# A change to a kernel

A Trainium2 kernel in raw Bass for eight cores. Each change is traced through the code before it is run; then its result is given, and at the end why.

## The inputs

From the reference program:

~~~python
kernel_name = 'mk_cond_seq_d1_seqx_r2_6d04ed'
~~~

The reference program's inputs, by name, type and shape, before any split over the cores:

~~~text
x: float32 [16, 512, 512]
cond_1024: float32 [16, 512]
L0_cond_ln1_w: float32 [512]
L0_cond_ln1_b: float32 [512]
L0_cond_ln2_w: float32 [512]
L0_cond_ln2_b: float32 [512]
L0_cond_wq: float32 [512, 512]
L0_cond_bq: float32 [512]
L0_cond_wk: float32 [512, 512]
L0_cond_bk: float32 [512]
L0_cond_wv: float32 [512, 512]
L0_cond_bv: float32 [512]
L0_cond_wo: float32 [512, 512]
L0_cond_bo: float32 [512]
L0_cond_wt_attn: float32 [512, 1024]
L0_cond_bt_attn: float32 [1024]
L0_cond_wt_ffn: float32 [512, 1024]
L0_cond_bt_ffn: float32 [1024]
L0_cond_w1: float32 [512, 2048]
L0_cond_b1: float32 [2048]
L0_cond_w2: float32 [2048, 512]
L0_cond_b2: float32 [512]
~~~

## The kernel

This version passes the check below. Parts that the changes do not touch are left out, as marked.

~~~python
from contextlib import ExitStack
import concourse.bass as bass
from concourse import mybir
ALU = mybir.AluOpType
ACT = mybir.ActivationFunctionType
AX = mybir.AxisListType
F32 = mybir.dt.float32
F32R = mybir.dt.float32r
P = 128
HI, LO = 0, 1
PASSES = [(HI, HI), (HI, LO), (LO, HI)]
Q_LO, Q_HI, K_HI, K_LO = range(4)
STACK_PARTS = [slice(Q_HI, K_HI + 1), slice(Q_LO, K_HI + 1, 2), slice(Q_HI, K_LO + 1, 2)]
EPS = 1e-5
DMA = 16
VECS = ("ln1_w", "ln1_b", "ln2_w", "ln2_b", "bq", "bk", "bv", "bt_attn", "bt_ffn", "b1")
def r(ap):
    return ap.bitcast(F32R)
def wait(eng, sem, value):
    if value > 0:
        eng.wait_ge(sem, value)
def conditioned_layer(nc, x, condT_in, vecs, wq, wk, wv, wo, bo, wt_attn, wt_ffn, w1, w2, b2, out):
    NB, T, D = x.shape
    KF = w1.shape[0]
    HD = 32
    NH = D // HD
    TT = T // P
    KD = D // P
    HG = P // HD
    NG = NH // HG
    RING = 8
    SUB = 4
    VW = 2 * HD + 1
    HALF = D // 2
# ... lines 35 to 43 left out
    def at(name, shape, offset):
        return nc.alloc_sbuf_tensor_at(name, shape, F32, offset=offset)
# ... lines 46 to 50 left out
    def sb(name, shape):
        n = 4
        for s in shape[1:]:
            n *= s
        return at(name, shape, take(n))
# ... lines 56 to 61 stand in the diff
    minus_half = sb("minus_half", [P, TT])
    stats = sb("stats", [P, TT, 6])
    mean_var = sb("mean_var", [P, TT, 2])
    neg_mean = sb("neg_mean", [P, TT])
    var_eps = sb("var_eps", [P, TT])
    rstd = sb("rstd", [P, TT])
    xz = sb("xz", [P, TT, D])
    xt = sb("xt", [P, T])
# ... lines 70 to 75 stand in the diff
    W_BYTES, FRING, RAW = 2 * KD * D * 4, 5, 4
    AHEAD = 3
    assert FRING == AHEAD + 2
    qkv_place = take(3 * W_BYTES)
    w_at = {n: at(f"w_{n}", [P, 2, KD, D], qkv_place + i * W_BYTES) for i, n in enumerate("kqv")}
    w_at["o"] = w_o
    w1_ring = at("w1_ring", [P, FRING, 2, KD, P], qkv_place)
    w2_ring = at("w2_ring", [P, FRING, 2, D], qkv_place + FRING * 2 * D * 4)
    raw = at("raw", [P, RAW, D], qkv_place + 2 * FRING * 2 * D * 4)
    assert 2 * FRING * 2 * D * 4 + RAW * D * 4 <= 3 * W_BYTES
    TILE = T * 4
    p_place, pf_place, halves_place, attnT_place = take(8 * TILE), take(4 * TILE), take(4 * TILE), take(8 * TILE)
    p_hi = at("p_hi", [P, 4, T], p_place)
    p_lo = at("p_lo", [P, 4, T], p_place + 4 * TILE)
    p_full = at("p_full", [P, 4, T], pf_place)
# ... lines 91 to 106 stand in the diff
    head_ones = sb("head_ones", [P, P])
# ... lines 108 to 113 stand in the diff
    zrows = staging
    lnT, fnT = [attnT, xnT], [xnT, attnT]
    hid, hid_full = p_hi, p_full
    with ExitStack() as whole:
        def sem(name):
            return whole.enter_context(nc.semaphore(name))
        st_pair, s_pair = (whole.enter_context(nc.psum_tensor(f"{name}_pair", [P, 2, 512], F32)) for name in ("st", "s"))
        ps = [pair[:, e, :] for pair in (st_pair, s_pair) for e in range(2)]
# ... lines 122 to 133 stand in the diff
        moments_done, rstd_done, z_done = sem("moments_done"), sem("rstd_done"), sem("z_done")
        x_turned, xt_copied, xn_hi, xn_lo = sem("x_turned"), sem("xt_copied"), sem("xn_hi"), sem("xn_lo")
        qk_ready, qk_hi, qk_lo = sem("qk_ready"), sem("qk_hi"), sem("qk_lo")
        stack_landed = [sem(f"stack_landed{i}") for i in range(RING)]
        v_ready, v_hi, v_lo = sem("v_ready"), sem("v_hi"), sem("v_lo")
        o_ready = sem("o_ready")
        s_ready, max_done = sem("s_ready"), sem("max_done")
        neg_turned, neg_copied = sem("neg_turned"), sem("neg_copied")
        neg_landed = [sem(f"neg_landed{i}") for i in range(2)]
        st_ready, exp_done, av_done = sem("st_ready"), sem("exp_done"), sem("av_done")
        split_dve, split_pool = sem("split_dve"), sem("split_pool")
        u_copied, halves_added, normed = sem("u_copied"), sem("halves_added"), sem("normed")
        halves_landed = [sem(f"halves_landed{i}") for i in range(2)]
        sum_landed = [sem(f"sum_landed{i}") for i in range(2)]
        recip_full, recip_hi, recip_done = sem("recip_full"), sem("recip_hi"), sem("recip_done")
        recip_row_landed, recip_spread = sem("recip_row_landed"), sem("recip_spread")
        head_ones_step = sem("head_ones_step")
        attn_hi, attn_lo = sem("attn_hi"), sem("attn_lo")
        resid_landed, resid_ready, res_done = sem("resid_landed"), sem("resid_ready"), sem("res_done")
        fstats_done, fmv_done, fmoments_done = sem("fstats_done"), sem("fmv_done"), sem("fmoments_done")
        frstd_done, fz_done, f_turned = sem("frstd_done"), sem("fz_done"), sem("f_turned")
        ft_copied, fn_hi, fn_lo, b2_added = sem("ft_copied"), sem("fn_hi"), sem("fn_lo"), sem("b2_added")
        fw_landed = [sem(f"fw_landed{i}") for i in range(RAW)]
# ... lines 157 to 164 stand in the diff
                 ("k", 0, 3, whole_slot(3)), ("q", 0, 3, whole_slot(4)), ("v", 0, 3, whole_slot(5)),
                 ("o", -1, 0, [24, 25, 27]), ("o", -1, 1, [28, 30, 31]), ("o", -1, 2, [33, 34, 36]),
                 ("o", -1, 3, [37, 38, 40]), ("k", 1, 0, whole_slot(9)), ("q", 1, 0, whole_slot(10)),
# ... lines 168 to 174 stand in the diff
                return SPREAD[i]
            return FIRST.get((kind, n), slots) if b == -1 else slots
# ... lines 177 to 183 stand in the diff
                return 18
            return unit_slots(b, i)[-1] + 1
        TURNS = sorted([(36 if t == 8 else SUB * t + 1, "neg", (t + 2) // NH, (t + 2) % NH // 2) for t in range(0, NH, 2)]
                       + [(23, "x", 1, 0), (27, "x", 1, 1), (30, "x", 1, 2), (34, "x", 1, 3)]
                       + [(50, "f", -1, 0), (51, "f", -1, 1), (53, "f", -1, 2), (54, "f", -1, 3)]
                       + [(32, "recip", 0, 0), (46, "recip", 0, 1), (62, "recip", 0, 2), (14, "recip", -1, 3)])
        ATTN_AT = [{37: (0, 0), 51: (0, 1)}, {3: (-1, 2), 18: (-1, 3), 47: (0, 0), 54: (0, 1)}]
# ... lines 191 to 202 stand in the diff
        FW_SPLIT_AT = {52: 0, 57: 2, 58: 1, 60: 3, 62: 4}
        FIRST_ORDER = [0, 2, 1, 3, 4, 5]
# ... lines 205 to 208 left out
        O_STEP = {4 + n: n for n in range(TT)}
        RES_STEP = {5 + n: n for n in range(TT)}
# ... lines 211 to 220 stand in the diff
        RESID_AT = {4: 0, 6: 1, 8: 2, 10: 3}
        MOMENTS2_AT, ROWS2_AT = 44, [47, 47, 48, 48]
        UNMAXED = NH * NB - 4
        def halves_for(bb, g):
# ... lines 225 to 230 stand in the diff
            return n % SUB in POOL_KT[n // 64]
        def tile_split(eng, n):
# ... lines 233 to 239 left out
        def bank_freed(b, i):
            freed = {"k": qk_lo, "q": qk_lo, "v": v_lo, "o": res_done}
# ... lines 242 to 286 left out
        def out_projection(pe, bank, n, part):
            for m in range(4 * part, 4 * part + 4):
                g, j = m // 3, m % 3
                a, c = PASSES[j]
                last = pe.matmul(bank[:], r(attnT[:, a, g, n * P:(n + 1) * P]), r(w_o[:, c, g, :]),
# ... lines 292 to 301 left out
        with nc.Block() as block:
            @block.tensor
            def _(pe):
# ... lines 305 to 320 stand in the diff
                    if part == 0:
# ... lines 322 to 325 left out
                    if kind in "qk":
                        if kind == "k" and n == 0:
                            wait(pe, xn_lo, KD * bb + part + 1)
                        for j, (a, c) in enumerate(PASSES):
                            last = pe.matmul(bank[:], r(w_at[kind][:, a, part, n * P:(n + 1) * P]),
# ... lines 331 to 334 left out
                    elif kind == "v":
                        half, tile = n // 2, 2 * (n % 2) + part // 2
                        o = bank[:, (part // 2) * HALF:(part // 2 + 1) * HALF]
                        for k in (2 * (part % 2), 2 * (part % 2) + 1):
                            for j, (a, c) in enumerate(PASSES):
                                last = pe.matmul(o, r(lnT[bb][:, a, k, tile * P:(tile + 1) * P]),
                                                 r(w_at["v"][:, c, k, half * HALF:(half + 1) * HALF]),
                                                 start=(k == 0 and j == 0), stop=(k == KD - 1 and j == 2))
                        if part == 3:
                            last.then_inc(v_ready, 1)
                    else:
                        if n == 0 and part == 0:
                            wait(pe, attn_lo, NG * (bb + 1))
                        last = out_projection(pe, bank, n, part)
                        if part == 2:
                            last.then_inc(o_ready, 1)
                def attend(b, live, tau):
                    rel, h, kt = lagging(tau, 3)
                    if rel in live:
# ... lines 354 to 360 stand in the diff
                            if last_heads:
# ... lines 362 to 368 left out
                def up(i, parts=range(KD)):
# ... lines 370 to 377 left out
                    for k in parts:
                        if c == 0:
                            wait(pe, fn_lo, KD * b + k + 1)
                        for j, (a, d) in enumerate(PASSES):
                            last = pe.matmul(HB[i % 2][:], r(w1_ring[:, i % FRING, a, k, :]), r(fnT[b][:, d, k, :]),
# ... lines 383 to 389 left out
                def one_pass(b, live):
# ... lines 391 to 393 left out
                    for tau in range(64):
# ... lines 395 to 403 left out
                        if rel in live and tau % 2 == 0:
# ... lines 405 to 407 left out
                            for e in range(2):
                                pe.matmul(S[e][:], r(stack[0:96, 0, h % RING, (s + e) * P:(s + e + 1) * P]),
                                          r(stack[0:96, 1, h % RING, :]), start=True, stop=True).then_inc(s_ready, 1)
                        if s == 2:
                            attend(b, live, tau)
                        for i, (_, rel, _, _) in enumerate(UNITS):
                            for part, slot in enumerate(unit_slots(b, i)):
                                if slot == tau and rel in live:
                                    project(b, i, part)
                        for i, (when, kind, rel, n) in enumerate(TURNS):
                            if when != tau or rel not in live or (kind == "x" and b == -1):
                                continue
# ... lines 420 to 431 stand in the diff
                                bank = f_bank(n) if kind == "f" else TR
                                if bank is TR:
# ... lines 434 to 436 left out
                                    wait(pe, ft_copied, n - 1)
# ... lines 438 to 448 stand in the diff
                            up(*UP_AT[tau])
# ... lines 450 to 468 stand in the diff
                    wait(pe, hid_lo, i + 1)
# ... lines 470 to 474 left out
                    for q in range(TT):
                        if c == 0 and b:
                            wait(pe, acc_read, TT * (b - 1) + q + 1)
                        for j, (a, d) in enumerate(PASSES):
                            last = pe.matmul(ACC[q][:], r(hid[:, 2 * (i % 2) + a, q * P:(q + 1) * P]),
# ... lines 480 to 485 left out
                for i in range(STEPS + 1):
# ... lines 487 to 498 left out
                    if i in O_STEP:
# ... lines 500 to 504 left out
                        for part in range(3):
                            last = out_projection(pe, TB[n % 2], n, part)
                        last.then_inc(o_ready, 1)
                    if i in TURN_STEP:
# ... lines 509 to 513 left out
                        for q in range(TT):
                            last = pe.transpose(TB[f % 2][:, q * P:(q + 1) * P], zrows[:, q, f * P:(f + 1) * P], ident[:])
                        last.then_inc(f_turned, 1)
            @block.scalar
            def _(act):
                def round_weight(n, h):
                    hi, _, words = w_piece(n, h)
                    act.wait_ge(w_landed[n, h], DMA)
                    act.activation(r(hi), words, ACT.Copy).then_inc(w_hi_done, 1)
                def round_fw(j):
                    hi, _, words = fw_piece(j)
# ... lines 525 to 528 left out
                        downs(act, j // 2 - FRING + 1)
# ... lines 530 to 540 stand in the diff
                    if kind in "qk":
# ... lines 542 to 550 stand in the diff
                        wait(act, av_done, 64 * bb - 32 if n < 2 else 64 * bb)
                        k, h = 2 * (n % 2), 8 * (n // 2)
                        act.activation(r(v_op[:, k:k + 2, h:h + 8, 0:HD]),
                                       bank[:].rearrange("p (k h e) -> p k h e", k=2, h=8), ACT.Copy).then_inc(v_hi, 1)
                def copy_u(bb, h):
                    wait(act, av_done, 64 * bb + SUB * h + 4)
                    wait(act, halves_landed[h % 2], 2 * DMA * (8 * bb + h // 2))
                    wait(act, sum_landed[h % 2], DMA * (8 * bb + h // 2))
                    act.activation(u_sb[:, h % 2, :], u_bank(NH * bb + h)[0:VW, :], ACT.Copy).then_inc(u_copied, 1)
                def attention_hi(bb, g):
# ... lines 561 to 565 left out
                    act.activation(r(attnT[:, HI, g, :]), halves_for(bb, g)[:, 0, :], ACT.Identity,
                                   bias=vec[:, col["bv"] + g:col["bv"] + g + 1]).then_inc(attn_hi, 1)
                def modulate_second(b, f, bank):
                    wait(act, f_turned, KD * b + f + 1)
                    wait(act, st_ready, 64 * NB - 16)
                    act.activation(f_mod[:, f, :], bank[:], ACT.Identity, bias=mod[:, 1, 1, f, b:b + 1],
                                   scale=mod[:, 1, 0, f, b:b + 1]).then_inc(ft_copied, 1)
                def one_pass(b, live):
                    if b == 0:
                        act.wait_ge(w_lo_done, len(W_PIECES))
                    for tau in range(64):
                        t, s = tau // SUB, tau % SUB
                        for when, kind, rel, n in TURNS:
# ... lines 579 to 585 left out
                            elif kind == "x" and b >= 0:
                                wait(act, x_turned, KD * bb + n + 1)
                                wait(act, xn_lo, KD * bb + n)
                                act.activation(xt[:], TR[:], ACT.Identity, bias=mod[:, 0, 1, n, bb:bb + 1],
                                               scale=mod[:, 0, 0, n, bb:bb + 1]).then_inc(xt_copied, 1)
                        for when, kind, rel, f in TURNS:
                            if kind == "f" and when + F_LAG == tau and rel in live:
                                if f == 0:
                                    act.wait_ge(mod_done, 2)
                                modulate_second(b + rel, f, f_bank(f))
                        if 0 in live:
# ... lines 597 to 599 left out
                            act.activation(r(p_hi[:, tau % 4, :]), ST[tau % 2][:], ACT.Exp, scale=SCALE)
# ... lines 601 to 603 left out
                                copy_u(b + rel, h)
# ... lines 605 to 612 stand in the diff
                            if evacuated_at(b, i) == tau and rel in live and kind != "o":
# ... lines 614 to 617 left out
                def modulate_first(f):
# ... lines 619 to 629 stand in the diff
                modulate_first(2)
                modulate_first(3)
                passes(one_pass)
                for i in range(STEPS):
# ... lines 634 to 637 left out
                    if i < 2:
                        tile_split(act, 64 * NB - SUB + i)
                    act.activation(hid_full[:, i % 2, :], HB[i % 2][:], ACT.Gelu,
                                   bias=vec[:, col["b1"] + i % KF:col["b1"] + i % KF + 1]).then_inc(gelu_done, 1)
# ... lines 642 to 645 left out
                    if i + AHEAD < STEPS:
                        round_fw(2 * (i + AHEAD))
# ... lines 648 to 669 stand in the diff
                    dve.tensor_tensor(r(lo), words, hi, ALU.subtract).then_inc(fw_lo, 1)
                def split_first_fw(j):
                    hi, lo, words = fw_piece(j)
                    dve.wait_ge(fw_landed[j % RAW], DMA * (j // RAW + 1))
                    dve.tensor_copy(r(hi), words).then_inc(fw_hi_first, 1)
                    dve.wait_ge(fw_hi_first, FIRST_ORDER.index(j) + 1)
                    dve.tensor_tensor(r(lo), words, hi, ALU.subtract).then_inc(fw_lo_first, 1)
                def split_turned(hi_done, lo_done, to, b, f, tile):
                    dve.tensor_copy(r(to[:, HI, f, :]), tile[:]).then_inc(hi_done, 1)
                    wait(dve, hi_done, KD * b + f + 1)
                    dve.tensor_tensor(r(to[:, LO, f, :]), tile[:], to[:, HI, f, :], ALU.subtract).then_inc(lo_done, 1)
# ... lines 681 to 693 left out
                def evacuate(b, i):
                    kind, rel, n, _ = UNITS[i]
                    bank, bb = G[i % 2], b + rel
# ... lines 697 to 704 stand in the diff
                        dve.tensor_tensor(r(v_op[:, k:k + 2, h:h + 8, HD:2 * HD]),
                                          bank[:].rearrange("p (k h e) -> p k h e", k=2, h=8),
                                          v_op[:, k:k + 2, h:h + 8, 0:HD], ALU.subtract).then_inc(v_lo, 1)
                    else:
                        residual(bb, n, bank)
                def split_probabilities(b, live, tau):
                    rel, h, kt = lagging(tau, 1)
                    n = 64 * (b + rel) + SUB * h + kt
                    if rel in live and not splits_on_pool(n):
                        wait(dve, exp_done, n + 1)
                        dve.tensor_tensor(r(p_lo[:, kt, :]), p_full[:, kt, :], p_hi[:, kt, :],
                                          ALU.subtract).then_inc(split_dve, 1)
# ... lines 717 to 736 left out
                def one_pass(b, live):
                    for tau in range(64):
# ... lines 739 to 766 left out
                        for when, kind, rel, f in TURNS:
# ... lines 768 to 775 left out
                            elif kind == "f" and tau == when + F_LAG + 1:
# ... lines 777 to 780 left out
                                split_turned(fn_hi, fn_lo, fnT[bb], bb, f, f_mod[:, f, :])
# ... lines 782 to 785 left out
                            reciprocals(b + rel, g)
# ... lines 787 to 794 stand in the diff
                            if i == 0:
                                dve.wait_ge(frstd_done, 1)
                                for h in range(NH - HG, NH):
                                    wait(dve, stack_landed[h % RING], 3 * DMA * 2 * NB)
                            dve.tensor_scalar(zrows[:, i, :], res[0][:, i, :], neg_mean[:, i:i + 1], rstd[:, i:i + 1],
                                              ALU.add, ALU.mult).then_inc(fz_done, 1)
# ... lines 801 to 808 left out
                for i in range(TT):
# ... lines 810 to 819 stand in the diff
                        split_probabilities(NB, {-1}, 0)
                    if i in DONE_STEP:
                        b = DONE_STEP[i]
                        for q in range(TT):
                            wait(dve, acc_ready, TT * b + q + 1)
                            wait(dve, b2_added, TT * b + q + 1)
                            dve.tensor_tensor(res[b][:, q, :], ACC[q][:], res[b][:, q, :], ALU.add).then_inc(acc_read, 1)
# ... lines 827 to 858 left out
            def _(pool):
# ... lines 860 to 868 left out
                def normal_rows(i, rows_in, rows_out, z):
                    pool.tensor_scalar(rows_out[:, i, :], rows_in[:, i, :], neg_mean[:, i:i + 1], rstd[:, i:i + 1],
                                       ALU.add, ALU.mult).then_inc(z, 1)
                def second_rows(bb, i):
                    if i == 0:
                        for h in range(NH - HG, NH):
                            wait(pool, stack_landed[h % RING], 3 * DMA * 2 * NB)
                        wait(pool, f_turned, KD * bb)
                    normal_rows(i, res[bb], zrows, fz_done)
# ... lines 878 to 884 stand in the diff
                    pool.tensor_tensor(res[bb][:, i, :], res[bb][:, i, :], b2_b[:], ALU.add).then_inc(b2_added, 1)
                def split_probabilities(b, live, tau):
                    rel, h, kt = lagging(tau, 1)
                    n = 64 * (b + rel) + SUB * h + kt
                    if rel in live and splits_on_pool(n):
                        wait(pool, exp_done, n + 1)
                        pool.tensor_tensor(r(p_lo[:, kt, :]), p_full[:, kt, :], p_hi[:, kt, :],
                                           ALU.subtract).then_inc(split_pool, 1)
                def split_weight(n, h):
                    hi, lo, words = w_piece(n, h)
                    pool.wait_ge(w_hi_done, W_PIECES.index((n, h)) + 1)
                    pool.tensor_tensor(r(lo), words, hi, ALU.subtract).then_inc(w_lo_done, 1)
                def add_halves(bb, g):
                    for i in range(2):
# ... lines 899 to 904 stand in the diff
                                   pattern=[[-1, P]], channel_multiplier=1).then_inc(ident_done, 1)
                pool.memset(head_ones_raw[:], 0.0).then_inc(head_ones_step, 1)
                for part in range(2):
                    pool.wait_ge(head_ones_step, part + 1)
                    pool.affine_select(out=head_ones_raw[:], in_=head_ones_raw[:], compare_op=ALU.not_equal,
                                       fill=1.0, base=-ROW - HG * part, pattern=[[-1, HG], [0, HD]],
# ... lines 911 to 948 left out
            def _(sp):
                def heads_out(bb, h):
                    j, g = h % HG, h // HG
                    wait(sp, u_copied, NH * bb + h + 1)
                    wait(sp, recip_done, NG * bb + g)
                    sp.dma_start(sums[16 * j:16 * j + 16, :], u_sb[2 * HD:VW, h % 2, :]).then_inc(sum_landed[h % 2], DMA)
                    if j == 0 and (bb, g) == (NB - 1, 2):
                        wait(sp, qk_ready, 2 * KD * NB)
                        wait(sp, v_ready, 4 * NB)
                    elif j == 0:
                        wait(sp, attn_lo, NG * bb + g - 1)
# ... lines 960 to 969 stand in the diff
                    for part in range(2):
                        sp.dma_start(rows[ROW + HG * part:ROW + HG * (part + 1), 1, :],
                                     recips[:, 1 + part, :]).then_inc(recip_row_landed, DMA)
                def load_fw(j):
                    i, c = j // 2, j // 2 % KF
                    if j >= RAW:
                        fw_split(sp, j - RAW)
                    words = raw[:, j % RAW, :]
                    if j % 2 == 0:
                        sp.dma_start(words.rearrange("p (k n) -> p k n", k=KD), w1[c]).then_inc(fw_landed[j % RAW], DMA)
# ... lines 980 to 985 left out
                def one_pass(b, live):
                    for tau in range(64):
# ... lines 988 to 994 left out
                        for when, kind, rel, n in TURNS:
                            if kind == "neg" and when + 2 == tau and rel in live:
                                bb = b + rel
                                wait(sp, neg_copied, 8 * bb + n + 1)
                                h = 2 * n % RING
                                sp.dma_start(stack[96:97, 0, h:h + 2, :].rearrange("a h t -> a (h t)"), rows[ROW:ROW + 2 * TT, 0, n % 2 * P:(n % 2 + 1) * P]
                                             ).then_inc(neg_landed[n % 2], DMA)
                        for rel, h in STACK_AT[b].get(tau, ()):
                            if rel not in live:
                                continue
                            bb, g, j = b + rel, h // HG, h % HG
                            wait(sp, qk_lo, 2 * KD * bb + 2 * g + 2)
# ... lines 1007 to 1013 stand in the diff
                                heads_out(b + rel, h)
                        if tau - 1 in RECIP_AT and RECIP_AT[tau - 1][0] in live:
                            recip_rows(b + RECIP_AT[tau - 1][0], RECIP_AT[tau - 1][1])
                        if b == NB - 1 and tau in FW_LOAD_AT:
                            if FW_LOAD_AT[tau] == 0:
                                wait(sp, qk_ready, 2 * KD * NB)
                                wait(sp, v_ready, 4 * NB)
                            load_fw(FW_LOAD_AT[tau])
# ... lines 1022 to 1040 stand in the diff
                        load_fw(RAW + 3)
                        heads_out(NB - 1, NH - 2)
# ... lines 1043 to 1048 left out
                    if i == 4:
                        wait(sp, attn_lo, NG * NB)
                        sp.dma_start(res[1], x_v[1]).then_inc(resid_landed, DMA)
# ... lines 1052 to 1062 left out
def kernel(**inputs):
# ... lines 1064 to 1067 left out
    D = x.shape[2]
# ... lines 1069 to 1080 left out
    for core in range(CORES):
# ... lines 1082 to 1088 left out
~~~

## The check

Each version is built for the chip and then run in the instruction-level simulator with its race detector on. The run must end, and the outputs must be finite and agree with the reference within bounds. A version can fail by a data race, a semaphore race, a deadlock, NaN or inf, wrong values, a read of memory that it has not written, or a refusal by the build. The simulator fills memory that was never written with NaN and refuses most reads of bytes that still belong to an earlier tile.

## Change 1, to the kernel above

~~~diff
--- before.py
+++ after.py
@@ -56,6 +56,7 @@
     ident = sb("ident", [P, P])
     vec = sb("vec", [P, n_vec])
     condT = sb("condT", [P, KD, NB])
+    t_sum = sb("t_sum", [P, 2, 2, KD, NB])
     one_plus = sb("one_plus", [P, 2, KD, NB])
     shift_part = sb("shift_part", [P, 2, 2, KD, NB])
     mod = sb("mod", [P, 2, 2, KD, NB])
@@ -70,6 +71,7 @@
     xnT_place = take(2 * KD * T * 4)
     xnT = at("xnT", [P, 2, KD, T], xnT_place)
     staging = sb("staging", [P, 4, T])
+    ones_row = sb("ones_row", [1, P])
     bo_b = sb("bo_b", [P, D])
     b2_b = sb("b2_b", [P, D])
     w_o = sb("w_o", [P, 2, KD, D])
@@ -91,16 +93,16 @@
     u_place = take(2 * TILE)
     u_sb = at("u_sb", [VW, 2, T], u_place)
     rows = at("rows", [P, 2, T], u_place)
+    bias_rows = at("bias_rows", [1, 2, D], u_place)
     ROW = 96
     halves = at("halves", [P, 2, 2, T], halves_place)
     third_halves = at("third_halves", [P, 2, T], qkv_place + (FRING - 1) * 2 * D * 4)
     attnT = at("attnT", [P, 2, NG, T], attnT_place)
     wt_raw = [[at(f"wt_raw_attn{h}", [P, KD, D], p_place + h * 4 * TILE) for h in range(2)],
-              [at(f"wt_raw_ffn{h}", [P, KD, D], xnT_place + h * 4 * TILE) for h in range(2)]]
+              [at(f"wt_raw_ffn{h}", [P, KD, D], xnT_place + (1 - h) * 4 * TILE) for h in range(2)]]
     w_raw = {"k": at("w_raw_k", [P, 2, KD, HALF], pf_place), "q": at("w_raw_q", [P, 2, KD, HALF], halves_place),
-             "v": at("w_raw_v", [P, 2, KD, HALF], p_place), "o": at("w_raw_o", [P, 2, KD, HALF], p_place + 4 * TILE)}
-    recip_b = sb("recip_b", [P, T])
-    t_rows = [[at(f"t_rows_attn{h}", [NB, D], attnT_place + h * TILE) for h in range(2)], [xt, recip_b]]
+             "v": at("w_raw_v", [P, 2, KD, HALF], xnT_place), "o": at("w_raw_o", [P, 2, KD, HALF], p_place + 4 * TILE)}
+    staging_second = at("staging_second", [P, 4, T], xnT_place + 4 * TILE)
     sums = sb("sums", [HG * 16, T // 16])
     recips = sb("recips", [HG * 16, 3, T // 16])
     head_ones_raw = sb("head_ones_raw", [P, P])
@@ -108,6 +110,7 @@
     neg_max = sb("neg_max", [P, 2, 2, TT])
     stack_place = take(2 * RING * T * 4)
     stack = at("stack", [P, 2, RING, T], stack_place)
+    xt_second = at("xt_second", [P, T], stack_place)
     f_mod = at("f_mod", [P, KD, T], stack_place)
     v_op = sb("v_op", [P, TT, NH, VW])
     res = [xz, halves[:].rearrange("p g c t -> p (g c) t")]
@@ -122,12 +125,13 @@
         ps += [whole.enter_context(nc.psum_tensor(f"ps{i}", [P, 512], F32)) for i in range(4, 8)]
         ST, S, G, TR, U = ps[0:2], ps[2:4], ps[4:6], ps[6], ps[7]
         ACC, HB, TB = ps[0:4], ps[4:6], ps[6:8]
-        vec_landed, cond_landed, bias_landed = sem("vec_landed"), sem("cond_landed"), sem("bias_landed")
+        vec_landed, cond_landed, bias_landed = sem("vec_landed"), sem("cond_landed"), [sem(f"bias_landed{i}") for i in range(2)]
+        row_ones_done, bias_spread, bias_copied = sem("row_ones_done"), sem("bias_spread"), sem("bias_copied")
         wt_landed = [[[sem(f"wt_landed{i}_{h}_{k}") for k in range(0, KD, 2)] for h in range(2)] for i in range(2)]
         w_landed = {(n, h): sem(f"w_landed_{n}{h}") for n in "kqvo" for h in range(2)}
         x0_landed = [sem(f"x0_landed{i}") for i in range(2)]
         ident_zero, ident_done, half_done, ones_done = sem("ident_zero"), sem("ident_done"), sem("half_done"), sem("ones_done")
-        t_ready, t_copied, t_turned = sem("t_ready"), sem("t_copied"), sem("t_turned")
+        t_ready, t_summed = sem("t_ready"), sem("t_summed")
         mod_step, mod_done = sem("mod_step"), sem("mod_done")
         w_hi_done, w_lo_done = sem("w_hi_done"), sem("w_lo_done")
         x_landed, stats_done, mv_done = sem("x_landed"), sem("stats_done"), sem("mv_done")
@@ -157,8 +161,8 @@
         fw_hi_first, fw_lo_first, fw_hi, fw_lo = sem("fw_hi_first"), sem("fw_lo_first"), sem("fw_hi"), sem("fw_lo")
         h_ready, gelu_done, hid_hi, hid_lo = sem("h_ready"), sem("gelu_done"), sem("hid_hi"), sem("hid_lo")
         down_done, acc_ready, acc_read, out_stored = sem("down_done"), sem("acc_ready"), sem("acc_read"), sem("out_stored")
-        W_PIECES = [("k", 0), ("q", 0), ("v", 0), ("k", 1), ("q", 1), ("v", 1), ("o", 0), ("o", 1)]
-        W_SPLIT_AT = {36: ("v", 0), 41: ("k", 1), 45: ("q", 1), 47: ("v", 1), 48: ("o", 0), 49: ("o", 1)}
+        W_PIECES = [("k", 0), ("q", 0), ("v", 0), ("k", 1), ("v", 1), ("q", 1), ("o", 0), ("o", 1)]
+        W_SPLIT_AT = {36: ("v", 0), 41: ("k", 1), 45: ("v", 1), 49: ("q", 1), 51: ("o", 0), 54: ("o", 1)}
         def whole_slot(t):
             return [SUB * t + s for s in range(SUB)]
         UNITS = [("k", 0, 2, whole_slot(0)), ("q", 0, 2, whole_slot(1)), ("v", 0, 2, whole_slot(2)),
@@ -168,7 +172,7 @@
                  ("v", 1, 0, whole_slot(11)), ("k", 1, 1, whole_slot(12)), ("q", 1, 1, whole_slot(13)),
                  ("v", 1, 1, [55, 57, 59, 60])]
         SPREAD = [[0, 1, 3, 4], [5, 6, 8, 9], [11, 12, 14, 15], [16, 17, 18, 19], [20, 22, 23, 24], [26, 28, 30, 31]]
-        FIRST = {("v", 0): [44, 44, 45, 45], ("k", 1): [46] * SUB, ("q", 1): [47] * SUB, ("v", 1): [56, 57, 59, 61]}
+        FIRST = {("v", 0): [44, 44, 45, 45], ("k", 1): [46] * SUB, ("q", 1): [47] * SUB, ("v", 1): [49, 50, 51, 52]}
         def unit_slots(b, i):
             kind, _, n, slots = UNITS[i]
             if b == 0 and i < len(SPREAD):
@@ -177,7 +181,7 @@
         def evacuated_at(b, i):
             kind, rel, n, _ = UNITS[i]
             if b == -1 and n == 1 and kind in "kq":
-                return 54 + (kind == "q")
+                return 47 + (kind == "q")
             if (kind, rel, n) == ("k", 1, 1):
                 return 53
             if (kind, rel, n) == ("k", 0, 3) and b:
@@ -191,12 +195,12 @@
         RECIP_AT = {23: (0, 0), 39: (0, 1), 55: (0, 2), 7: (-1, 3)}
         STACK_LATE = {45: [(1, 0)], 47: [(1, 1)], 48: [(1, 2)], 49: [(1, 3)], 57: [(1, 4)], 58: [(1, 5)], 60: [(1, 6)]}
         STACK_AT = {-1: {45: [(1, 0)], 47: [(1, 1)], 48: [(1, 2)], 49: [(1, 3)],
-                         56: [(1, 4)], 60: [(1, 5)], 61: [(1, 6)], 62: [(1, 7)]},
+                         52: [(1, 4)], 56: [(1, 5)], 60: [(1, 6)], 62: [(1, 7)]},
                     0: STACK_LATE | {12: [(0, 8)], 13: [(0, 9)], 14: [(0, 10)], 16: [(0, 11)],
                                      26: [(0, 12)], 27: [(0, 13)], 29: [(0, 14)], 32: [(0, 15)]},
                     1: {0: [(0, 7)], 10: [(0, 8)], 11: [(0, 9)], 13: [(0, 10)], 16: [(0, 11)],
                         26: [(0, 12)], 27: [(0, 13)], 29: [(0, 14)], 32: [(0, 15)]}}
-        WARM_UP = 15
+        WARM_UP = 28
         STEPS = NB * KF
         FIRST_PIECES = 2 * AHEAD
         FW_LOAD_AT = {40: 0, 41: 1, 42: 2, 43: 3, 53: 4, 60: 5, 61: 6}
@@ -211,10 +215,10 @@
         STATS_STEP = {6 + n: n for n in range(TT)}
         TURN_STEP = {10 + f: f for f in range(KD)}
         DONE_STEP = {KF + 1: 0, STEPS: 1}
-        CONDITION_AT = {slot: (1 - i // KD, i % KD) for i, slot in enumerate((49, 51, 52, 54, 55, 57, 58, 60))}
-        T_COPY_AT, T_TURN_AT, MODULATION_AT = {55: 1, 61: 0}, {62: 1, 63: 0}, 63
-        T_BANKS = [[ps[4], ps[5]], [ps[0], ps[1]]]
-        MOD_BANK = [[ps[7][:, 0:KD * NB], ps[6][:, 0:KD * NB]], [ps[7][:, h * KD * NB:(h + 1) * KD * NB] for h in range(2)]]
+        WT_LOAD_AT = {1: 1, 5: 0}
+        CONDITION_AT = {11: (1, [0]), 12: (1, [1]), 13: (1, [2]), 14: (1, [3]), 19: (0, [0, 1]), 20: (0, [2, 3])}
+        SCALE_AT, SHIFT_AT = 15, 21
+        MOD_BANK = [[ps[7], ps[6]], [ps[6], ps[6]]]
         POOL_KT = [(3,), (1, 3)]
         ADD_HALVES_AT = {27: (0, 0), 43: (0, 1), 59: (0, 2), 11: (-1, 3)}
         MOMENTS_AT, ROWS_AT = 15, {16: 0, 17: 1, 19: 2, 20: 3}
@@ -225,6 +229,8 @@
             return third_halves if (bb, g) == (NB - 1, 2) else halves[:, g % 2]
         def f_bank(f):
             return TR if f % 2 == 0 else G[1]
+        def staging_for(bb, g):
+            return staging_second if (bb, g) == (0, 1) else staging
         def u_bank(head):
             return S[0] if head >= UNMAXED and head % 2 == 0 else U
         def splits_on_pool(n):
@@ -305,16 +311,11 @@
                 def condition(i, h, k):
                     if k % 2 == 0:
                         pe.wait_ge(wt_landed[i][h][k // 2], DMA)
-                    last = pe.matmul(T_BANKS[i][h][0:NB, :], condT[:, k, :], wt_raw[i][h][:, k, :],
-                                     start=(k == 0), stop=(k == KD - 1))
+                    for f in range(KD):
+                        last = pe.matmul(MOD_BANK[i][h][:, (k * KD + f) * NB:(k * KD + f + 1) * NB],
+                                         wt_raw[i][h][:, k, f * P:(f + 1) * P], condT[:, k, :], start=True, stop=True)
                     if k == KD - 1:
                         last.then_inc(t_ready, 1)
-                def turn_condition(i, h):
-                    pe.wait_ge(t_copied, 2 * i + 2 - h)
-                    for k in range(KD):
-                        last = pe.transpose(MOD_BANK[i][h][:, k * NB:(k + 1) * NB], t_rows[i][h][0:NB, k * P:(k + 1) * P],
-                                            ident[0:NB, 0:NB])
-                    last.then_inc(t_turned, 1)
                 def project(b, i, part):
                     kind, rel, n, subs = UNITS[i]
                     bank, bb = G[i % 2], b + rel
@@ -354,7 +355,7 @@
                         n = 64 * (b + rel) + SUB * h + kt
                         tile_split(pe, n)
                         if n == 0:
-                            wait(pe, mod_done, 2)
+                            wait(pe, mod_done, 1)
                         if kt == 0:
                             last_heads = NH * (b + rel) + h >= UNMAXED
                             wait(pe, u_copied, NH * (b + rel) + h - last_heads)
@@ -420,12 +421,18 @@
                             if kind == "neg":
                                 wait(pe, max_done, 32 * (b + rel) + 4 * n + 4)
                                 wait(pe, *turn_bank_freed(b, i))
+                                if b == 0 and when > min(CONDITION_AT):
+                                    pe.wait_ge(t_summed, 3)
+                                if b == 0 and when > max(CONDITION_AT):
+                                    pe.wait_ge(t_summed, 4)
                                 pe.transpose(TR[0:2 * TT, 0:P], neg_max[:, n % 2].rearrange("p h q -> p (h q)"),
                                              ident[:]).then_inc(neg_turned, 1)
                             elif kind == "recip":
                                 wait(pe, *turn_bank_freed(b, i))
                                 spread_recips(b + rel, n)
                             else:
+                                if kind == "x" and b == 0 and n == 0:
+                                    pe.wait_ge(t_summed, 4)
                                 rows_done, rows_of, turned = ((z_done, xz, x_turned) if kind == "x"
                                                               else (fz_done, zrows, f_turned))
                                 wait(pe, rows_done, TT * (b + rel + 1))
@@ -438,11 +445,12 @@
                                 for q in range(TT):
                                     last = pe.transpose(bank[:, q * P:(q + 1) * P], rows_of[:, q, n * P:(n + 1) * P], ident[:])
                                 last.then_inc(turned, 1)
-                        if b == -1 and tau in CONDITION_AT:
-                            h, k = CONDITION_AT[tau]
-                            condition(1, h, k)
-                        if b == -1 and tau in T_TURN_AT:
-                            turn_condition(1, T_TURN_AT[tau])
+                        if b == 0 and tau in CONDITION_AT:
+                            h, ks = CONDITION_AT[tau]
+                            if ks[0] == 0:
+                                pe.wait_ge(neg_copied, 3 - h + (h == 0))
+                            for k in ks:
+                                condition(1, h, k)
                         if s != 2:
                             attend(b, live, tau)
                         if b == NB - 1 and tau in UP_AT:
@@ -450,19 +458,22 @@
                 pe.wait_ge(ident_done, 1)
                 for _ in range(WARM_UP):
                     pe.matmul(ps[7][:, 0:P], ident[:], ident[:], start=True, stop=True)
+                pe.wait_ge(row_ones_done, 1)
+                for i in range(2):
+                    pe.wait_ge(bias_landed[i], DMA)
+                    pe.matmul(ps[2 + i][:], ones_row[0:1, :], bias_rows[0:1, i, :], start=True, stop=True).then_inc(bias_spread, 1)
                 pe.wait_ge(cond_landed, DMA)
-                for h in (1, 0):
-                    for k in range(KD):
-                        condition(0, h, k)
-                        if (h, k) == (0, 0):
-                            turn_condition(0, 1)
+                for k in range(KD):
+                    condition(0, 1, k)
                 pe.wait_ge(z_done, TT)
                 for f in range(KD):
+                    if f >= 2:
+                        pe.wait_ge(bias_copied, f - 1)
                     for q in range(TT):
                         last = pe.transpose(ps[f][:, q * P:(q + 1) * P], xz[:, q, f * P:(f + 1) * P], ident[:])
                     last.then_inc(x_turned, 1)
-                    if f == 0:
-                        turn_condition(0, 0)
+                for k in range(KD):
+                    condition(0, 0, k)
                 passes(one_pass)
                 def down(i):
                     b, c = i // KF, i % KF
@@ -530,11 +541,6 @@
                     if j == 2 * (FRING - 1):
                         wait(act, attn_lo, NG + 3)
                     act.activation(r(hi), words, ACT.Copy).then_inc(fw_hi, 1)
-                def copy_condition(i, h):
-                    act.wait_ge(t_ready, 2 * i + 2 - h)
-                    if i:
-                        act.wait_ge(xn_lo, KD)
-                    act.activation(t_rows[i][h][0:NB, :], T_BANKS[i][h][0:NB, :], ACT.Copy).then_inc(t_copied, 1)
                 def evacuate(b, i):
                     kind, rel, n, _ = UNITS[i]
                     bank, bb = G[i % 2], b + rel
@@ -542,9 +548,12 @@
                         wait(act, qk_ready, unit_index(kind, bb, n) + 1)
                         if kind == "k":
                             for j in range(HG):
-                                wait(act, stack_landed[(n + 1) % 2 * HG + j], 3 * DMA * (2 * bb + (n + 1) // 2))
+                                if (bb, n) == (0, 2):
+                                    wait(act, stack_landed[j], 3 * DMA)
+                                if (bb, n) != (0, 1):
+                                    wait(act, stack_landed[(n + 1) % 2 * HG + j], 3 * DMA * (2 * bb + (n + 1) // 2))
                         part, bias = (K_HI, col["bk"]) if kind == "k" else (Q_HI, col["bq"])
-                        act.activation(r(staging[:, part, :]), bank[:], ACT.Identity,
+                        act.activation(r(staging_for(bb, n)[:, part, :]), bank[:], ACT.Identity,
                                        bias=vec[:, bias + n:bias + n + 1]).then_inc(qk_hi, 1)
                     elif kind == "v":
                         wait(act, v_ready, 4 * bb + n + 1)
@@ -605,8 +614,6 @@
                         if 0 in live:
                             act.activation(p_full[:, tau % 4, :], ST[tau % 2][:], ACT.Exp,
                                            scale=SCALE).then_inc(exp_done, 1)
-                        if b == -1 and tau in T_COPY_AT:
-                            copy_condition(1, T_COPY_AT[tau])
                         if b == -1 and tau in W_SPLIT_AT:
                             round_weight(*W_SPLIT_AT[tau])
                         for i, (kind, rel, _, _) in enumerate(UNITS):
@@ -619,11 +626,12 @@
                     act.wait_ge(x_turned, f + 1)
                     act.wait_ge(mod_done, 1)
                     wait(act, xn_lo, f - 1)
-                    act.activation((xt, recip_b)[f % 2][:], ps[f][:], ACT.Identity, bias=mod[:, 0, 1, f, 0:1],
+                    act.activation((xt, xt_second)[f % 2][:], ps[f][:], ACT.Identity, bias=mod[:, 0, 1, f, 0:1],
                                    scale=mod[:, 0, 0, f, 0:1]).then_inc(xt_copied, 1)
-                copy_condition(0, 1)
+                for i, bias_b in enumerate((bo_b, b2_b)):
+                    act.wait_ge(bias_spread, i + 1)
+                    act.activation(bias_b[:], ps[2 + i][:], ACT.Copy).then_inc(bias_copied, 1)
                 round_weight("k", 0)
-                copy_condition(0, 0)
                 round_weight("q", 0)
                 modulate_first(0)
                 modulate_first(1)
@@ -648,22 +656,29 @@
                         round_fw(2 * (i + AHEAD) + 1)
             @block.vector
             def _(dve):
-                def modulation(i):
+                def modulation(i, parts):
                     w, b, t = col["ln%d_w" % (i + 1)], col["ln%d_b" % (i + 1)], col[("bt_attn", "bt_ffn")[i]]
                     def over_batch(c):
                         return vec[:, c:c + KD].unsqueeze(2).broadcast_to([P, KD, NB])
-                    shift_ps, scale_ps = (part.rearrange("p (f b) -> p f b", f=KD) for part in MOD_BANK[i])
-                    dve.wait_ge(t_turned, 2 * i + 1 + i)
-                    dve.scalar_tensor_tensor(one_plus[:, i], scale_ps, 1.0, over_batch(t + KD), ALU.add, ALU.add
-                                             ).then_inc(mod_step, 1)
-                    dve.wait_ge(mod_step, 4 * i + 1)
-                    dve.tensor_tensor(mod[:, i, 0], one_plus[:, i], over_batch(w), ALU.mult).then_inc(mod_step, 1)
-                    dve.tensor_tensor(shift_part[:, i, 0], one_plus[:, i], over_batch(b), ALU.mult).then_inc(mod_step, 1)
-                    dve.wait_ge(mod_step, 4 * i + 3)
-                    dve.tensor_tensor(shift_part[:, i, 1], shift_part[:, i, 0], over_batch(t), ALU.add).then_inc(mod_step, 1)
-                    dve.wait_ge(mod_step, 4 * i + 4)
-                    dve.wait_ge(t_turned, 2 * i + 2)
-                    dve.tensor_tensor(mod[:, i, 1], shift_part[:, i, 1], shift_ps, ALU.add).then_inc(mod_done, 1)
+                    def summed(h):
+                        parts_of = MOD_BANK[i][h][:, 0:KD * KD * NB].rearrange("p (k f b) -> p f b k", k=KD, f=KD)
+                        dve.wait_ge(t_ready, 2 * i + 2 - h)
+                        dve.tensor_reduce(t_sum[:, i, h], parts_of, AX.X, ALU.add).then_inc(t_summed, 1)
+                        dve.wait_ge(t_summed, 2 * i + 2 - h)
+                        return t_sum[:, i, h]
+                    if "scale" in parts:
+                        scale_sum = summed(1)
+                        dve.scalar_tensor_tensor(one_plus[:, i], scale_sum, 1.0, over_batch(t + KD), ALU.add, ALU.add
+                                                 ).then_inc(mod_step, 1)
+                        dve.wait_ge(mod_step, 4 * i + 1)
+                        dve.tensor_tensor(mod[:, i, 0], one_plus[:, i], over_batch(w), ALU.mult).then_inc(mod_step, 1)
+                        dve.tensor_tensor(shift_part[:, i, 0], one_plus[:, i], over_batch(b), ALU.mult).then_inc(mod_step, 1)
+                        dve.wait_ge(mod_step, 4 * i + 3)
+                        dve.tensor_tensor(shift_part[:, i, 1], shift_part[:, i, 0], over_batch(t), ALU.add).then_inc(mod_step, 1)
+                    if "shift" in parts:
+                        shift_sum = summed(0)
+                        dve.wait_ge(mod_step, 4 * i + 4)
+                        dve.tensor_tensor(mod[:, i, 1], shift_part[:, i, 1], shift_sum, ALU.add).then_inc(mod_done, 1)
                 def split_fw(j):
                     hi, lo, words = fw_piece(j)
                     dve.wait_ge(fw_hi, j + 1 - FIRST_PIECES)
@@ -697,8 +712,9 @@
                     if kind in "qk":
                         wait(dve, qk_hi, unit_index(kind, bb, n) + 1)
                         hi, lo, bias = (K_HI, K_LO, col["bk"]) if kind == "k" else (Q_HI, Q_LO, col["bq"])
-                        dve.scalar_tensor_tensor(r(staging[:, lo, :]), bank[:], vec[:, bias + n:bias + n + 1],
-                                                 staging[:, hi, :], ALU.add, ALU.subtract).then_inc(qk_lo, 1)
+                        to = staging_for(bb, n)
+                        dve.scalar_tensor_tensor(r(to[:, lo, :]), bank[:], vec[:, bias + n:bias + n + 1],
+                                                 to[:, hi, :], ALU.add, ALU.subtract).then_inc(qk_lo, 1)
                     elif kind == "v":
                         wait(dve, v_hi, 4 * bb + n + 1)
                         k, h = 2 * (n % 2), 8 * (n // 2)
@@ -787,8 +803,10 @@
                         if b >= 0 and tau - 1 in ATTN_AT[b]:
                             rel, g = ATTN_AT[b][tau - 1]
                             attention_lo(b + rel, g)
-                        if b == -1 and tau == MODULATION_AT:
-                            modulation(1)
+                        if b == 0 and tau == SCALE_AT:
+                            modulation(1, ("scale",))
+                        if b == 0 and tau == SHIFT_AT:
+                            modulation(1, ("shift",))
                         for i, slot in enumerate(ROWS2_AT):
                             if b != NB - 1 or slot != tau:
                                 continue
@@ -810,10 +828,10 @@
                     dve.tensor_scalar(xz[:, i, :], xz[:, i, :], neg_mean[:, i:i + 1], rstd[:, i:i + 1],
                                       ALU.add, ALU.mult).then_inc(z_done, 1)
                 dve.wait_ge(vec_landed, DMA)
-                modulation(0)
+                modulation(0, ("scale", "shift"))
                 for f in range(KD):
                     dve.wait_ge(xt_copied, f + 1)
-                    split_turned(xn_hi, xn_lo, lnT[0], 0, f, (xt, recip_b)[f % 2])
+                    split_turned(xn_hi, xn_lo, lnT[0], 0, f, (xt, xt_second)[f % 2])
                 passes(one_pass)
                 for i in range(STEPS + 1):
                     if i == 0:
@@ -878,7 +896,7 @@
                 def residual_bias(bb, i):
                     if i == 0:
                         pool.wait_ge(resid_landed, DMA * (bb + 1))
-                        pool.wait_ge(bias_landed, 2 * DMA)
+                        pool.wait_ge(bias_copied, 2)
                     pool.tensor_tensor(res[bb][:, i, :], res[bb][:, i, :], bo_b[:], ALU.add).then_inc(resid_ready, 1)
                 def add_b2(bb, i):
                     wait(pool, fz_done, TT * bb + i + 1)
@@ -899,6 +917,7 @@
                         wait(pool, halves_landed[i], 2 * DMA * (8 * bb + 2 * g + 2))
                     a = halves_for(bb, g)[:, 0, :]
                     pool.tensor_tensor(a, a, halves_for(bb, g)[:, 1, :], ALU.add).then_inc(halves_added, 1)
+                pool.memset(ones_row[:], 1.0).then_inc(row_ones_done, 1)
                 pool.memset(ident[:], 0.0).then_inc(ident_zero, 1)
                 pool.wait_ge(ident_zero, 1)
                 pool.affine_select(out=ident[:], in_=ident[:], compare_op=ALU.not_equal, fill=1.0, base=0,
@@ -960,10 +979,11 @@
                     for c in range(2):
                         sp.dma_start(halves_for(bb, g)[HD * j:HD * (j + 1), c, :],
                                      u_sb[HD * c:HD * (c + 1), h % 2, :]).then_inc(halves_landed[h % 2], DMA)
-                def load_condition(i, weight):
-                    for h in (1, 0):
-                        for k in range(0, KD, 2):
-                            sp.dma_start(wt_raw[i][h][:, k:k + 2], weight[h, :, k:k + 2]).then_inc(wt_landed[i][h][k // 2], DMA)
+                def load_condition(i, weight, h):
+                    for k in range(0, KD, 2):
+                        sp.dma_start(wt_raw[i][h][:, k:k + 2], weight[h, :, k:k + 2]).then_inc(wt_landed[i][h][k // 2], DMA)
+                def load_weight(n, h):
+                    sp.dma_start(w_raw[n][:, h], W_IN[n][h]).then_inc(w_landed[n, h], DMA)
                 def recip_rows(bb, g):
                     wait(sp, recip_done, NG * bb + g + 1)
                     wait(sp, recip_spread, NG * bb + g)
@@ -1007,7 +1027,14 @@
                             wait(sp, st_ready, 64 * bb + SUB * (h - RING) + 4)
                             for i, parts in enumerate(STACK_PARTS):
                                 sp.dma_start(stack[HD * i:HD * (i + 1), :, h % RING, :],
-                                             staging[HD * j:HD * (j + 1), parts, :]).then_inc(stack_landed[h % RING], DMA)
+                                             staging_for(bb, g)[HD * j:HD * (j + 1), parts, :]).then_inc(stack_landed[h % RING], DMA)
+                        if b == 0 and tau in WT_LOAD_AT:
+                            if WT_LOAD_AT[tau]:
+                                wait(sp, w_lo_done, W_PIECES.index(("v", 1)) + 1)
+                            else:
+                                for h in range(HG, 2 * HG):
+                                    wait(sp, stack_landed[h], 3 * DMA)
+                            load_condition(1, wt_ffn, WT_LOAD_AT[tau])
                         if s == 0:
                             rel, h = (0, t - 2) if t >= 2 else (-1, t + NH - 2)
                             if rel in live:
@@ -1022,19 +1049,18 @@
                 sp.dma_start(condT[:], condT_in).then_inc(cond_landed, DMA)
                 for i in range(2):
                     sp.dma_start(xz[:, 2 * i:2 * i + 2, :], x_v[0, :, 2 * i:2 * i + 2, :]).then_inc(x0_landed[i], DMA)
-                load_condition(0, wt_attn)
+                W_IN = {"k": wk, "q": wq, "v": wv, "o": wo}
+                load_condition(0, wt_attn, 1)
+                for i, bias in enumerate((bo, b2)):
+                    sp.dma_start(bias_rows[0:1, i, :], bias.rearrange("(a d) -> a d", a=1)).then_inc(bias_landed[i], DMA)
+                load_weight("k", 0)
+                load_weight("q", 0)
                 sp.dma_start(vec[:], vecs).then_inc(vec_landed, DMA)
-                W_IN = {"k": wk, "q": wq, "v": wv, "o": wo}
-                for n, h in (("k", 0), ("q", 0), ("k", 1), ("q", 1)):
-                    sp.dma_start(w_raw[n][:, h], W_IN[n][h]).then_inc(w_landed[n, h], DMA)
-                sp.wait_ge(t_ready, 2)
-                for n, h in W_PIECES:
-                    if n in "kq":
-                        continue
-                    sp.dma_start(w_raw[n][:, h], W_IN[n][h]).then_inc(w_landed[n, h], DMA)
-                sp.dma_start(bo_b[:], bo.rearrange("(a d) -> a d", a=1).partition_broadcast(P)).then_inc(bias_landed, DMA)
-                sp.dma_start(b2_b[:], b2.rearrange("(a d) -> a d", a=1).partition_broadcast(P)).then_inc(bias_landed, DMA)
-                load_condition(1, wt_ffn)
+                load_condition(0, wt_attn, 0)
+                for n, h in W_PIECES[2:]:
+                    if n == "o" and h == 0:
+                        sp.wait_ge(t_ready, 1)
+                    load_weight(n, h)
                 passes(one_pass)
                 for i in range(STEPS):
                     if i == 0:
~~~

### Trace

1. Hunks in order:
- Allocations: t_sum, ones_row, bias_rows (over u_place), staging_second (xnT_place + 4 tiles), xt_second (stack_place). The wt_raw_ffn halves are swapped, w_raw v moves to xnT_place, and recip_b and t_rows go.
- Semaphores: bias_landed becomes a pair; row_ones_done, bias_spread, bias_copied and t_summed are new; t_copied and t_turned go.
- Schedule: W_PIECES, W_SPLIT_AT, FIRST, evacuation at 47/48, STACK_AT[-1], WARM_UP.
- WT_LOAD_AT, CONDITION_AT, SCALE_AT, SHIFT_AT; MOD_BANK[1] is ps[6] for both halves.
- PE: condition yields two-column products on 128 partitions directly, with waits on t_summed, neg_copied and bias_copied.
- ACT: bias copies, the staging choice, a skipped stack wait.
- DVE: modulation reduces over k and is split in two.
- Pool: ones_row. SP: loads reordered, the FFN weight load inside pass 0.

2. Bias spread. SP lands both bias_rows rows on their own semaphores. Pool writes ones_row, and PE waits for `row_ones_done` and `bias_landed[i]`. The K=1 matmuls have fp32 operands on partition 0 and write 512 columns, one bank, in ps[2] and ps[3]. ACT copies them after bias_spread 1 and 2. The x transposes reuse ps[2] and ps[3] behind `pe.wait_ge(bias_copied, f - 1)`: f=2 waits 1, f=3 waits 2. The `rows` slices printed start at partition 96 or above, away from partition 0. Pool waits `bias_copied, 2` before reading bo_b.

3. Condition products. With KD=4, NB=2 the columns (k*4+f)*2 run 0..31, each pair written once. Each uses start=True. As the Trainium skill's PSUM page states, first_mm clears bits over the bank, not data, and nothing here accumulates, so the earlier products survive. The reduce views them as p f b k over X, giving [P,4,2], the shape of t_sum[:, i, h]. DVE has one PSUM input there.

4. modulation(0): t_ready 1 is h=1, 2 is h=0; t_summed 1, 2. mod_step goes 1, 3, 4, mod_done 1. PE runs condition(0,0) after the x transposes; ACT needs mod_done 1, which needs t_ready 2, and PE gets there without ACT's modulate: its bias_copied waits come earlier in ACT's queue. ACT's round_weight calls wait only for DMA. No cycle.

5. Attention weight memory. wt_raw_attn1 is at p_place+4 tiles, shared with w_raw o; SP waits `t_ready, 1` before o, and that is the h=1 product. wt_raw_attn0 at p_place is later p_hi; the first Exp depends on PE's ST, which comes after condition(0,0).

6. xnT memory. w_raw v occupies 4 tiles at xnT_place; wt_raw_ffn1 lands there at tau 1 behind `w_lo_done, index(v,1)+1` = 5. Pool's lo order makes 5 cover both v pieces and their hi. wt_raw_ffn0 lands on staging_second after stack_landed[4..7] reach 48; those head copies are issued at 52, 56, 60, 62 of pass -1. The x turn n=0 waits t_summed 4, so both products are read before xnT is rewritten for batch 1.

7. Staging. k unit (0,1) skips its wait, as it writes staging_second. Unit (0,2) writes staging and waits stack_landed[j] ≥ 48 for heads 0..3, the readers of the old contents. It closes. For xt_second, f=3 waits xn_lo 2, so the f=1 reader is done; the stack is filled after qk_lo, which follows xn_lo 4.

8. Bank TR = ps[6] in pass 0. TURNS gives neg at tau 57 of pass -1 with rel 1, n=0 (t=14). In pass 0: tau 1 n=1, tau 9 n=2, tau 17 n=3, tau 25 n=4. SP waits `neg_copied, 8 * bb + n + 1`, so the counts are n=0→1, n=1→2, n=2→3, n=3→4. Each turn writes TR[0:8, 0:128], later read by its copy.

9. CONDITION_AT runs h=1 at 11..14 and h=0 at 19, 20. The guard is `pe.wait_ge(neg_copied, 3 - h + (h == 0))`. For h=0, at tau 19, it is 3-0+1 = 4: the turn at 17 is copied. For h=1, at tau 11, it is 3-1+0 = 2: this is met by the n=1 turn at tau 1. The last turn in TR is n=2, issued at tau 9, and its copy makes 3. The guard is one short.

10. Does something else order the n=2 copy before tau 11's matmuls? `turn_bank_freed` stands only before turns, and no turn falls at 10 or 11. The wt_landed waits concern DMA that began at tau 1. S at tau 10 and attend at tau 10 (lag 3, tile 7) concern older work. The next t_summed wait is at 17. A wait of ST on Exp of tau 9 could cover the copy only if the copy sits ahead of that Exp on ACT; those lines are left out. SP reads the copied rows only at when + 2 = 11, and the h=0 guard at the same distance asks for the full count, so slot distance alone does not give the order.

11. Consequence: condition(1, 1, 0) writes TR columns 0..7 on all partitions, including the eight holding neg_max of heads 4 and 5, while the copy may still read them. The addresses overlap, and two engines are on one bank and quadrant. The PSUM page calls that a collision even for disjoint columns.

12. Remaining TR uses: neg at 17 waits t_summed 3, so the scale sum is read before TR is reused; neg at 25 and x at 23 wait 4. DVE at 15 needs t_ready 3 from PE tau 14, and at 21 t_ready 4 from tau 20. PE tau 17 waits on DVE's tau 15 sum, which needs only PE tau 14: no cycle. MOD_BANK[0]'s ps[7] is released by `mod_done, 1` before the first AV. f modulation waits mod_done 2.

13. Weighing: everything else traced closes. The riskiest access is the PE write to TR at tau 11, whose wait is 2 where the preceding turn's copy signals 3. Only an incidental wait in the left-out ST or ACT lines could save it. The forecast is an unordered write against the neg_max copy, reported as a data race on PSUM.

Verdict before the run: it fails with a data race (chance of passing: 14 in 100).

### Result

The version failed with a data race.

~~~text
PsumBankConflict: PSUM bank conflict (core 0): PE WRITE(ps6) and the earlier Activation READ(ps6) both use PSUM bank 6, partitions 0-31, and nothing orders them: the earlier instruction is Activation instruction #45 and engine PE is only synchronized with Activation instructions through #44.
Prior Instruction I-2860 : ACT Activation out=[dt.float32r@rows_74_set+98304:[[1024, 8], [1, 128]]] in=[dt.float32@ps6_set:[[512, 8], [1, 128]], 0, 1, 0] func=ActivationFunctionType.Copy  update:S[neg_copied]++1
Current Instruction I-448 :  PE Matmult out=[dt.float32@ps6_set:[[512, 128], [1, 2]]] in=[dt.float32@condT_45_set:[[8, 128], [1, 2]], dt.float32@wt_raw_ffn1_82_set:[[2048, 128], [1, 128]]] start_tensor_calc=True stop_tensor_calc=True tile_size=(128, 128) tile_position=(0, 0) 
Prior Instruction Traceback:
  File 
~~~

## Trying a fix

Step 9 already found this. In the message, the PE write to ps6 from `wt_raw_ffn1` and `condT` is the first scale product. Activation instruction #45 is the copy raising `neg_copied`. The guard must give 3 for h=1 and keep 4 for h=0.

~~~diff
--- before.py
+++ after.py
@@ -449,5 +449,5 @@
                             h, ks = CONDITION_AT[tau]
                             if ks[0] == 0:
-                                pe.wait_ge(neg_copied, 3 - h + (h == 0))
+                                pe.wait_ge(neg_copied, 4 - h)
                             for k in ks:
                                 condition(1, h, k)
~~~

With `4 - h` the products at slot 11 start only after the third copy, that of the turn at slot 9, and those at slot 19 keep their count of 4. The new risk is a cycle, if the left-out ACT lines place that copy behind work that needs PE past slot 11. The wait at slot 19 has the same distance from its turn, so this is unlikely. A second race hidden by the first remains possible. Chance of passing: 88 in 100.

The patched version passed the check.

The run confirms that the count `4 - h` removes the reported conflict and that the wait at slot 11 brings no deadlock; the patched version was not run on a chip. The patch cures the fault. It makes the first scale products, and what PE issues behind them, wait for the copy of the turn at slot 9. The forecast's case against a cycle was a guess at left-out ACT lines.

## Why change 1 failed

The deciding rule is in the message and in the Trainium skill's page on PSUM: two engines may not touch one bank and quadrant with nothing to order them. Before the change, the FFN products went to `ps[0]` and `ps[1]` and their turns to `ps[7]`, never to `TR`. Where the accesses overlap, a chip raises `PSUM_COLLISION` and the copy can read wrong values. If PE merely runs first, the products of slot 11 overwrite columns 0 to 7 of the turned maxima before they are copied. A chip can therefore be harmed (not run).

The trace in hindsight. The forecast of a data race was right, and the pass of the patched version bears out the cause. Step 9 decided it; its guard values 2 and 4 hold, as do the turn slots of step 8 and columns 0 to 7 of step 11. Step 10 rested on left-out ST and ACT lines and kept open an incidental order through an Exp; the message closes that doubt. Step 2 is incomplete: `u_sb` also shares partition 0 of `u_place` with `bias_rows`.

To carry over. When new PE writes borrow a PSUM bank between existing turns, list every earlier turn with the count that its copy signals, and evaluate the guard separately for each branch of its expression; here one branch was exact and the other one short.
